# A change to a kernel

A Trainium2 kernel in raw Bass. Each change is traced through the code before it is run; then its result is given, and at the end why.

## The inputs

From the reference program:

~~~python
kernel_name = 'mk_xattn_ffn_d2_seqx_r8_725ac4'
~~~

The reference program's inputs, by name, type and shape:

~~~text
x: float32 [4, 512, 128]
ctx_1024: float32 [4, 32, 128]
mask_BxS2_bf0: bool [4, 32]
L0_xattn_Wq: float32 [128, 128]
L0_xattn_bq: float32 [128]
L0_xattn_Wk: float32 [128, 128]
L0_xattn_bk: float32 [128]
L0_xattn_Wv: float32 [128, 128]
L0_xattn_bv: float32 [128]
L0_xattn_Wo: float32 [128, 128]
L0_xattn_bo: float32 [128]
L0_ffn_w_red: float32 [128, 16]
L0_ffn_wg: float32 [8, 16]
L0_ffn_W1: float32 [8, 128, 256]
L0_ffn_b1: float32 [8, 256]
L0_ffn_W2: float32 [8, 256, 128]
L0_ffn_b2: float32 [8, 128]
L1_xattn_Wq: float32 [128, 128]
L1_xattn_bq: float32 [128]
L1_xattn_Wk: float32 [128, 128]
L1_xattn_bk: float32 [128]
L1_xattn_Wv: float32 [128, 128]
L1_xattn_bv: float32 [128]
L1_xattn_Wo: float32 [128, 128]
L1_xattn_bo: float32 [128]
L1_ffn_gate_w: float32 [16, 128]
L1_ffn_gate_bias: float32 [16]
L1_ffn_w1: float32 [16, 96, 128]
L1_ffn_w2: float32 [16, 128, 96]
L1_ffn_w3: float32 [16, 96, 128]
L1_ffn_ws1: float32 [96, 128]
L1_ffn_ws2: float32 [128, 96]
L1_ffn_ws3: float32 [96, 128]
~~~

## The kernel

This version passes the check below. Parts that the changes do not touch are left out, as marked.

~~~python
from contextlib import ExitStack
import concourse.bass as bass
from concourse import mybir
F32 = mybir.dt.float32
F32R = mybir.dt.float32r
BF16 = mybir.dt.bfloat16
U8 = mybir.dt.uint8
ALU = mybir.AluOpType
ACT = mybir.ActivationFunctionType
AX = mybir.AxisListType.X
P = 128
C = 128
B = 4
TPB = 4
NT = B * TPB
CH = TPB * P
KV = 32
H1 = 16
D1 = C // H1
E0 = 8
R0 = 16
G0 = 16
E1 = 16
I1 = 96
R1 = E1 * I1 // P
NG = 4
TOPG = 2
TOPK = 4
SCALE = 2.5
EPS = 1e-5
BIG = 1e30
LAG = 2
CTX_COLS, W_COLS = B * KV, 4 * C
(STATS, NORM, XT, SCORES, SOFTMAX, ATTN_T, OUT, NORM2, XT2, LOGITS, GATES, GATES_T, BIAS2) = ITEMS = range(13)
LINKS0 = 14
PACK_A = {"ident": P, "ctxT": B * KV, "attn0_w": 4 * C, "cols": 6, "order8": E0, "bo0": C}
PACK_B = {"attn1_w": 4 * C, "b1col": R0, "gate1T": E1, "gbias": E1, "blk": H1, "below": NG * NG, "bo1": C}
def xattn_moe_kernel(nc, a, out):
    with ExitStack() as ctx:
        def sb(name, shape, dt=F32):
            return ctx.enter_context(nc.sbuf_tensor(name, shape, dt))
        def sem(name):
            return ctx.enter_context(nc.semaphore(name))
        bank = [ctx.enter_context(nc.psum_tensor(f"bank{i}", [P, 512], F32)) for i in range(8)]
# ... lines 45 to 47 left out
        def part(buf, widths, name):
            at = 0
            for n, w in widths.items():
                if n == name:
                    return buf[:, at:at + w]
                at += w
# ... lines 54 to 73 left out
        gu1f = wf[:, :].rearrange("p (w n) -> p w n", w=2)
# ... lines 75 to 79 left out
        gu1h = sb("gu1h", [C, 2, R1 * P + I1], F32R)
        gu1l = sb("gu1l", [C, 2, R1 * P + I1], F32R)
# ... lines 82 to 110 left out
        st = sb("st", [P, 2, TPB, 6])
        mv = sb("mv", [P, 2, TPB, 2])
        ve = sb("ve", [P, 2, TPB])
        rstd = sb("rstd", [P, 2, TPB])
        xn = sb("xn", [P, 2, TPB, C])
        xT = sb("xT", [C, 2, CH])
        s0 = sb("s0", [P, TPB, KV])
        m0 = sb("m0", [P, TPB])
        z0 = sb("z0", [P, TPB])
        attn0 = sb("attn0", [P, TPB, KV])
        aT0 = sb("aT0", [KV, CH])
        lg0 = sb("lg0", [P, TPB, E0])
        lt0 = sb("lt0", [P, TPB, E0])
        oh0 = sb("oh0", [P, TPB, E0])
        gate0 = sb("gate0", [P, TPB, 2, E0])
        gateh0 = sb("gateh0", [P, TPB, E0], F32R)
        act = sb("act", [P, 4, 512])
        hm = sb("hm", [P, 4, 512])
        Vblk = hm[:, :, :].rearrange("p b (h k) -> p b h k", h=H1)
        sel1f = act[0:2 * E1, :, :].rearrange("p a n -> p (a n)")[:, 0:R1 * P].rearrange("p (r n) -> p r n", r=R1)
        aT1 = act[:, 0:2, :].rearrange("p a (g n) -> p a g n", g=4)
        qT = act[:, 2:4, :]
        sc1 = sb("sc1", [P, 2, H1, KV])
        at1 = sb("at1", [P, 2, H1, KV])
        an1 = sb("an1", [P, 2, H1, KV])
        sel0f = an1[0:2 * E0, :, :, :].rearrange("p a h k -> p (a h k)").rearrange("p (e n) -> p e n", e=E0)
        mx1 = sb("mx1", [P, 2, H1])
        z1 = sb("z1", [P, 2, H1])
        rz1 = sb("rz1", [P, 2, H1])
        sg = sb("sg", [P, NT, E1])
        sbs = sb("sbs", [P, NT, E1])
# ... lines 142 to 191 left out
        s.guh_ready = sem("guh_ready")
        s.gul_ready = sem("gul_ready")
# ... lines 194 to 215 left out
        s.hm_ready = sem("hm_ready")
        s.hm_used = sem("hm_used")
        s.o_added = sem("o_added")
        s.q_mm = sem("q_mm")
        s.qT_ready = sem("qT_ready")
# ... lines 221 to 232 left out
        s.sg_ready = sem("sg_ready")
# ... lines 234 to 247 left out
        s.ln_rstd = [sem(f"ln_rstd{k}") for k in range(4)]
        s.xn_ready = [sem(f"xn_ready{k}") for k in range(4)]
        s.tr_ready = [sem(f"tr_ready{k}") for k in range(4)]
        s.xT_ready = [sem(f"xT_ready{k}") for k in range(4)]
# ... lines 252 to 255 left out
        block = ctx.enter_context(nc.Block())
        def tiles(buf, b):
            return buf[:, bass.ds(b * TPB, TPB)]
        def chunk(buf, b):
            return buf[:, bass.ds(b * CH, CH)]
        def cut(buf, r):
            return buf[:, r * P:(r + 1) * P]
        def quarters(n):
            return bank[n][:, :].rearrange("p (j c) -> p j c", j=TPB)
        def over(col, width):
            return col.unsqueeze(2).broadcast_to([P, col.shape[1], width])
        def rows_of(row, n):
            return row.unsqueeze(1).broadcast_to([P, n, row.shape[1]])
        def side(r, last_chunk):
            return [r - 1] if 1 <= r <= len(ITEMS) and not last_chunk else []
        def starts(i, first):
            b, off = divmod(i - first, TPB)
            return [b] if off == 0 and 0 <= b < B else []
        QUERY, LN3, ADD, LN4, T4, LG4 = -1, -2, 7, 8, 9, 10
        LATE = {0: "add", 1: "norm", 2: "transpose", 3: "logits", 4: "scores", 5: "groups", 6: "pick", 7: "gates", 9: "turn"}
        REST = range(1, B)
        @block.sync
        def _(sp):
            sp.dma_start(tiles(x, 0), x_dram[0]).then_inc(s.ld_x[0], 16)
            sp.dma_start(pack_a[:, :], a["pack_a"]).then_inc(s.ld_a, 16)
            sp.dma_start(pack_b[:, :], a["pack_b"]).then_inc(s.ld_b, 16)
            for b in range(1, B):
                sp.dma_start(tiles(x, b), x_dram[b]).then_inc(s.ld_x[b], 16)
            sp.dma_start(w2_0[:, :, :], a["w2_0"]).then_inc(s.ld_w2_0, 16)
            sp.dma_start(w2_1[:, :, :], a["w2_1"]).then_inc(s.ld_w2_1, 16)
            sp.dma_start(ws2[:, :], a["ws2"]).then_inc(s.ld_w2_1, 16)
            sp.wait_ge(s.w1l_ready, 4)
            sp.dma_start(gu1f, a["gu1"]).then_inc(s.ld_gu, 16)
            for b in range(B):
                sp.wait_ge(s.o_added1, b + 1)
                sp.dma_start(out_dram[b], tiles(x, b)).then_inc(s.stored, 16)
            sp.wait_ge(s.stored, 16 * B)
        @block.scalar
        def _(act_e):
# ... lines 295 to 298 left out
            act_e.dma_start(mask8[:, :], a["mask"].broadcast_to([P, B * KV])).then_inc(s.ld_mask, 16)
            def copy_xT(k, b, n):
                act_e.wait_ge(s.tr_ready[k], b + 1)
                nc.scalar.copy(xT[:, k % 2, :], bank[n][:, :]).then_inc(s.xT_ready[k], 1)
            def round_xT(k, b):
                act_e.wait_ge(s.xT_ready[k], b + 1)
                nc.scalar.copy(chunk(xTh, b), xT[:, k % 2, :]).then_inc(s.xTh_ready[k], 1)
            def item(n, b):
                if n == XT:
                    copy_xT(0, b, 5)
                elif n == SCORES:
                    act_e.wait_ge(s.s0_shifted, b + 1)
                    nc.scalar.activation(s0[:, :, :], s0[:, :, :], ACT.Exp).then_inc(s.exp0_ready, 1)
                elif n == ATTN_T:
                    act_e.wait_ge(s.aT0_mm, b + 1)
                    nc.scalar.copy(aT0[:, :], bank[7][0:KV, :]).then_inc(s.aT0_ready, 1)
                elif n == XT2:
                    copy_xT(1, b, 6)
                    round_xT(1, b)
                elif n == LOGITS:
                    act_e.wait_ge(s.lt0_ready, b + 1)
                    nc.scalar.activation(lt0[:, :, :], lt0[:, :, :], ACT.Exp).then_inc(s.ex0_ready, 1)
                elif n == GATES_T:
                    act_e.wait_ge(s.gT0_mm, b + 1)
                    nc.scalar.copy(gTs[:, :], bank[5][0:2 * E0, :]).then_inc(s.gTs_ready, 1)
                    act_e.wait_ge(s.gTs_ready, b + 1)
                    nc.scalar.copy(chunk(gT, b)[0:2 * E0], gTs[:, :]).then_inc(s.gT0_ready, 1)
# ... lines 326 to 354 left out
            act_e.wait_ge(s.ld_b, 16)
            def experts0(c, last_chunk=False):
                for r in range(R0):
                    act_e.wait_ge(s.h_ready, c * R0 + (r + 1))
                    if r >= 4:
                        act_e.wait_ge(s.hm_ready, c * R0 + (r - 3))
                    nc.scalar.activation(act[:, r % 4, :], bank[r % 2][:, :], ACT.Gelu,
                                         bias=b1col[:, r:r + 1]).then_inc(s.act_ready, 1)
                    for n in side(r, last_chunk):
                        item(n, c + 1)
            for c in range(B - 1):
                experts0(c)
            experts0(B - 1, last_chunk=True)
            def query(b):
                copy_xT(2, b, 6)
                act_e.wait_ge(s.q_mm, b + 1)
                if b >= 2:
                    act_e.wait_ge(s.s1_mm, TPB * (b - 1))
                nc.scalar.activation(qT[:, b % 2, :], bank[7][:, :], ACT.Identity, bias=bq1s[:, :],
                                     scale=float(D1) ** -0.5).then_inc(s.qT_ready, 1)
            def exp1(i):
                act_e.wait_ge(s.s1_shifted, i + 1)
                if i >= 2:
                    act_e.wait_ge(s.an1_ready, i - 1)
                nc.scalar.activation(at1[:, i % 2, :, :], sc1[:, i % 2, :, :], ACT.Exp).then_inc(s.exp1_ready, 1)
            def attn_copy(i):
                act_e.wait_ge(s.t1_mm, i + 1)
                if i >= 2:
                    act_e.wait_ge(s.av_mm, i - 1)
                nc.scalar.copy(aT1[:, i % 2, :, :], quarters(2 + i % 2)).then_inc(s.aT1_ready, 1)
            def logits1(b):
                act_e.wait_ge(s.lg1_mm, b + 1)
                nc.scalar.activation(tiles(sg, b), quarters(7)[:, :, 0:E1], ACT.Exp, scale=-1.0).then_inc(s.sg_ready, 1)
            def round_gu(n):
                w, q = divmod(n, 4)
                act_e.wait_ge(s.ld_gu, 16)
                width = (R1 * P + I1) // 4
                nc.scalar.copy(gu1h[:, w, q * width:(q + 1) * width], gu1f[:, w, q * width:(q + 1) * width]).then_inc(s.guh_ready, 1)
            query(0)
            for i in range(NT + 3):
                if 2 <= i < NT + 2:
                    attn_copy(i - 2)
                for b in starts(i, TPB + QUERY):
                    if b + 1 < B:
                        query(b + 1)
                if i < NT:
                    exp1(i)
                if i % 2 == 0 and i // 2 < 8:
                    round_gu(i // 2)
                for b in starts(i, T4):
                    copy_xT(3, b, 6)
                    round_xT(3, b)
                for b in starts(i, LG4):
                    logits1(b)
            def turn_copy(b, n):
                act_e.wait_ge(s.gT1_mm, b + 1)
                nc.scalar.copy(chunk(gT, b)[0:2 * E1], bank[n][0:2 * E1, :]).then_inc(s.gT1_ready, 1)
            turn_copy(0, 6)
            def experts1(c, first=False):
                for r in range(R1 + 1):
                    m = P if r < R1 else I1
                    act_e.wait_ge(s.h_ready1, c * (R1 + 1) + (r + 1))
                    if r >= 4:
                        act_e.wait_ge(s.hm_ready1, c * (R1 + 1) + (r - 3))
                    nc.scalar.activation(act[0:m, r % 4, :], bank[r % 2][0:m, :], ACT.Silu).then_inc(s.act_ready1, 1)
                    if first and LATE.get(r) == "transpose":
                        copy_xT(3, B - 1, 6)
                        round_xT(3, B - 1)
                    if first and LATE.get(r) == "logits":
                        logits1(B - 1)
                    if first and LATE.get(r) == "turn":
                        for b in REST:
                            turn_copy(b, 6 + (b + 1) % 2)
            experts1(0, first=True)
            with act_e.Fori(1, B) as c:
                experts1(c)
        @block.gpsimd
        def _(pool):
            n_step = [0]
            def step(ins):
                n_step[0] += 1
                ins.then_inc(s.pool_step, 1)
                pool.wait_ge(s.pool_step, n_step[0])
            def rstd_of(k, b):
                pool.wait_ge(s.ln_var[k], b + 1)
                pool.wait_ge(s.pool_step, 1)
                nc.gpsimd.tensor_scalar(ve[:, k % 2, :], mv[:, k % 2, :, 1], EPS, None, ALU.add).then_inc(s.ln_eps[k], 1)
                pool.wait_ge(s.ln_eps[k], b + 1)
                nc.gpsimd.tensor_tensor(rstd[:, k % 2, :], ve[:, k % 2, :], mhalf[:, 0:TPB], ALU.pow).then_inc(s.ln_rstd[k], 1)
            def low_half(k, b):
                pool.wait_ge(s.xTh_ready[k], b + 1)
                nc.gpsimd.tensor_tensor(chunk(xTl, b), xT[:, k % 2, :], chunk(xTh, b).bitcast(F32),
                                        ALU.subtract).then_inc(s.xTl_ready[k], 1)
            def low_w1(q):
                pool.wait_ge(s.w1h_ready, q + 1)
                nc.gpsimd.tensor_tensor(w1l[:, q * 512:(q + 1) * 512], w1f[:, q * 512:(q + 1) * 512],
                                        w1h[:, q * 512:(q + 1) * 512].bitcast(F32), ALU.subtract).then_inc(s.w1l_ready, 1)
            def block_diagonal(src, dst, b, ready):
                nc.gpsimd.tensor_tensor(dst[:, b, :, :], rows_of(src[:, b * KV:(b + 1) * KV], H1),
                                        over(blk, KV), ALU.mult).then_inc(ready, 1)
            step(nc.gpsimd.memset(mhalf[:, :], -0.5))
            step(nc.gpsimd.memset(R0w[:, :], 0.0))
            step(nc.gpsimd.memset(R1w[:, :], 0.0))
            rstd_of(0, 0)
            nc.gpsimd.memset(gT[:, :].bitcast(F32), 0.0).then_inc(s.cleared, 1)
            nc.gpsimd.memset(sel1[:, :, :].bitcast(F32), 0.0).then_inc(s.cleared, 1)
            pool.wait_ge(s.wgss_ready, 1)
            step(nc.gpsimd.tensor_scalar(wgss[:, :], wgss[:, :], 1e-8, None, ALU.max))
            nc.gpsimd.tensor_tensor(wginv[:, :], wgss[:, :], mhalf[0:E0, 0:1], ALU.pow).then_inc(s.wginv_ready, 1)
            pool.wait_ge(s.ld_b, 16)
            pool.wait_ge(s.kv_ready, 4)
            for b in range(B):
                block_diagonal(vT1, Vblk, b, s.vblk_ready)
# ... lines 468 to 470 left out
            for q in range(1, 4):
                low_w1(q)
            nc.gpsimd.tensor_copy(R1w[:, 0:E1], gate1T).then_inc(s.r1_ready, 1)
            nc.gpsimd.tensor_scalar(bo16[:, :], bo1, 1.0 / H1, None, ALU.mult).then_inc(s.bo16_ready, 1)
            pool.wait_ge(s.bo16_ready, 1)
            for b in range(B):
                pool.wait_ge(s.v1_copied, b + 1)
                nc.gpsimd.tensor_tensor(V1[:, b, :, :], V1[:, b, :, :],
                                        bo16[:, :].unsqueeze(1).broadcast_to([P, 4, C]), ALU.add).then_inc(s.v1_ready, 1)
                block_diagonal(kT1, Kblk, b, s.kblk_ready)
            for b in range(1, B):
                rstd_of(0, b)
                rstd_of(1, b)
                low_half(1, b)
            pool.wait_ge(s.ld_mask, 16)
            for b in range(B):
                nc.gpsimd.tensor_scalar(maskrow[:, b, :, :], rows_of(mask8[:, b * KV:(b + 1) * KV], H1), -BIG / P, None,
                                        ALU.mult).then_inc(s.mask_ready, 1)
            rstd_of(2, 0)
            for i in range(NT + 3):
                if 1 <= i <= NT:
                    t = i - 1
                    pool.wait_ge(s.rz1_ready, t + 1)
                    if t >= 2:
                        pool.wait_ge(s.t1_mm, t - 1)
                    nc.gpsimd.tensor_tensor(an1[:, t % 2, :, :], at1[:, t % 2, :, :], over(rz1[:, t % 2, :], KV),
                                            ALU.mult).then_inc(s.an1_ready, 1)
                for b in starts(i, TPB + LN3):
                    if b + 1 < B:
                        rstd_of(2, b + 1)
                for b in starts(i, LN4):
                    rstd_of(3, b)
                for b in starts(i, T4):
                    low_half(3, b)
                if i % 2 == 0 and i // 2 < 8:
                    n = i // 2
                    w, q = divmod(n, 4)
                    width = (R1 * P + I1) // 4
                    own = slice(q * width, (q + 1) * width)
                    pool.wait_ge(s.guh_ready, n + 1)
                    nc.gpsimd.tensor_tensor(gu1l[:, w, own], gu1f[:, w, own], gu1h[:, w, own].bitcast(F32),
                                            ALU.subtract).then_inc(s.gul_ready, 1)
            rstd_of(3, B - 1)
            low_half(3, B - 1)
        @block.vector
        def _(v):
            n_link = [0]
            def step(ins):
                n_link[0] += 1
                ins.then_inc(s.dve_link, 1)
                v.wait_ge(s.dve_link, n_link[0])
            def statistics(k, b):
                xc = tiles(x, b)
                for j in range(TPB):
                    last = nc.vector.bn_stats(st[:, k % 2, j, :], xc[:, j, :])
                last.then_inc(s.ln_stats[k], 1)
                v.wait_ge(s.ln_stats[k], b + 1)
                for j in range(TPB):
                    last = nc.vector.bn_aggr(mv[:, k % 2, j, :], st[:, k % 2, j, :])
                last.then_inc(s.ln_var[k], 1)
            def normalise(k, b):
                xc = tiles(x, b)
                v.wait_ge(s.ln_rstd[k], b + 1)
                for j in range(TPB):
                    last = nc.vector.tensor_scalar(xn[:, k % 2, j, :], xc[:, j, :], mv[:, k % 2, j, 0:1],
                                                   rstd[:, k % 2, j:j + 1], ALU.subtract, ALU.mult)
                last.then_inc(s.xn_ready[k], 1)
            def add_to_x(b, n, ready, signal):
                v.wait_ge(ready, b + 1)
                nc.vector.tensor_tensor(tiles(x, b), tiles(x, b), quarters(n), ALU.add).then_inc(signal, 1)
                v.wait_ge(signal, b + 1)
            n_item = [0]
            def item_step(b, ins):
                n_item[0] += 1
                ins.then_inc(s.item_link, 1)
                v.wait_ge(s.item_link, b * LINKS0 + n_item[0])
            def item(n, b):
                if n == STATS:
                    n_item[0] = 0
                    statistics(0, b)
                elif n == NORM:
                    normalise(0, b)
                elif n == SCORES:
                    v.wait_ge(s.s0_mm, b + 1)
                    own = bass.ds(b * KV, KV)
                    item_step(b, nc.vector.tensor_tensor(s0[:, :, :], quarters(6)[:, :, own],
                                                         rows_of(s0bias[:, own], TPB), ALU.add))
                    item_step(b, nc.vector.tensor_reduce(m0[:, :], s0[:, :, :], AX, ALU.max))
                    nc.vector.tensor_tensor(s0[:, :, :], s0[:, :, :], over(m0[:, :], KV), ALU.subtract).then_inc(s.s0_shifted, 1)
                elif n == SOFTMAX:
                    v.wait_ge(s.exp0_ready, b + 1)
                    item_step(b, nc.vector.tensor_reduce(z0[:, :], s0[:, :, :], AX, ALU.add))
                    item_step(b, nc.vector.reciprocal(z0[:, :], z0[:, :]))
                    nc.vector.tensor_tensor(attn0[:, :, :], s0[:, :, :], over(z0[:, :], KV), ALU.mult).then_inc(s.attn0_ready, 1)
                elif n == OUT:
                    add_to_x(b, 5, s.out0_mm, s.x1_ready)
                    statistics(1, b)
                elif n == NORM2:
                    normalise(1, b)
                elif n == LOGITS:
                    v.wait_ge(s.lg0_mm, b + 1)
                    item_step(b, nc.vector.tensor_copy(lg0[:, :, :], quarters(7)[:, :, 0:E0]))
                    item_step(b, nc.vector.tensor_reduce(m0[:, :], lg0[:, :, :], AX, ALU.max))
                    nc.vector.tensor_tensor(lt0[:, :, :], lg0[:, :, :], over(m0[:, :], E0), ALU.subtract).then_inc(s.lt0_ready, 1)
                elif n == GATES:
                    item_step(b, nc.vector.tensor_tensor(oh0[:, :, :], lg0[:, :, :], over(m0[:, :], E0), ALU.is_equal))
                    item_step(b, nc.vector.tensor_tensor(oh0[:, :, :], oh0[:, :, :], rows_of(order8, TPB), ALU.mult))
                    item_step(b, nc.vector.tensor_reduce(m0[:, :], oh0[:, :, :], AX, ALU.max))
                    item_step(b, nc.vector.tensor_tensor(oh0[:, :, :], oh0[:, :, :], over(m0[:, :], E0), ALU.is_equal))
                    v.wait_ge(s.ex0_ready, b + 1)
                    item_step(b, nc.vector.tensor_reduce(z0[:, :], lt0[:, :, :], AX, ALU.add))
                    item_step(b, nc.vector.reciprocal(z0[:, :], z0[:, :]))
                    item_step(b, nc.vector.tensor_tensor(oh0[:, :, :], oh0[:, :, :], over(z0[:, :], E0), ALU.mult))
                    item_step(b, nc.vector.tensor_copy(gateh0[:, :, :], oh0[:, :, :]))
                    nc.vector.tensor_copy(gate0[:, :, 0, :], gateh0[:, :, :].bitcast(F32))
                    nc.vector.tensor_tensor(gate0[:, :, 1, :], oh0[:, :, :], gateh0[:, :, :].bitcast(F32),
                                            ALU.subtract).then_inc(s.gate0_ready, 1)
                    assert n_item[0] == LINKS0
                elif n == BIAS2:
                    add_to_x(b, 6, s.b2_mm, s.b2_added)
# ... lines 591 to 594 left out
            v.wait_ge(s.ld_a, 16)
            nc.vector.tensor_scalar(bqrep[:, :], ones[:, :], cols[:, 1:2], None, ALU.mult).then_inc(s.dve_const, 1)
            item(NORM, 0)
            v.wait_ge(s.ld_rows, 16)
# ... lines 599 to 602 left out
            v.wait_ge(s.wginv_ready, 1)
            nc.vector.tensor_scalar(wgn[:, :], wg_sb, wginv[:, 0:1], None, ALU.mult).then_inc(s.wgn_ready, 1)
            v.wait_ge(s.v0_mm, 1)
            nc.vector.tensor_tensor(V0[:, :, :], quarters(4)[0:KV], bo0[0:KV].unsqueeze(1).broadcast_to([KV, B, C]),
# ... lines 607 to 610 left out
            v.wait_ge(s.r0_mm, 1)
            v.wait_ge(s.ln_rstd[0], 1)
            nc.vector.tensor_copy(R0w[:, 0:E0], bank[4][:, P:P + E0]).then_inc(s.r0_ready, 1)
            for n in range(OUT, len(ITEMS)):
                item(n, 0)
            for b in range(1, B):
                v.wait_ge(s.ld_x[b], 16)
            def experts0(c, last_chunk=False):
                for r in range(R0):
                    v.wait_ge(s.act_ready, c * R0 + (r + 1))
                    v.wait_ge(s.e_ready, c * E0 + (r // 2 + 1))
                    if r >= 4:
                        v.wait_ge(s.hm_used, c * R0 + (r - 3))
                    nc.vector.tensor_tensor(hm[:, r % 4, :], act[:, r % 4, :], bank[2 + r // 2 % 2][:, :],
                                            ALU.mult).then_inc(s.hm_ready, 1)
                    for n in side(r, last_chunk):
                        item(n, c + 1)
                v.wait_ge(s.hm_used, c * R0 + R0)
                nc.vector.tensor_tensor(tiles(x, c), tiles(x, c), quarters(4), ALU.add).then_inc(s.o_added, 1)
            for c in range(B - 1):
                experts0(c)
            v.wait_ge(s.o_added, B - 1)
            statistics(2, 0)
            experts0(B - 1, last_chunk=True)
            v.wait_ge(s.o_added, B)
            normalise(2, 0)
            def shift(i):
                v.wait_ge(s.s1_mm, i + 1)
                scores = bank[i % 2][:, :].rearrange("p (h k) -> p h k", h=H1)
                nc.vector.tensor_reduce(mx1[:, i % 2, :], scores, AX, ALU.max).then_inc(s.mx1_ready, 1)
                v.wait_ge(s.mx1_ready, i + 1)
                if i >= 2:
                    v.wait_ge(s.exp1_ready, i - 1)
                nc.vector.tensor_tensor(sc1[:, i % 2, :, :], scores, over(mx1[:, i % 2, :], KV),
                                        ALU.subtract).then_inc(s.s1_shifted, 1)
            def total(i):
                v.wait_ge(s.exp1_ready, i + 1)
                nc.vector.tensor_reduce(z1[:, i % 2, :], at1[:, i % 2, :, :], AX, ALU.add).then_inc(s.z1_ready, 1)
                v.wait_ge(s.z1_ready, i + 1)
                nc.vector.reciprocal(rz1[:, i % 2, :], z1[:, i % 2, :]).then_inc(s.rz1_ready, 1)
            def add_attention(b):
                v.wait_ge(s.av_mm, TPB * (b + 1))
                nc.vector.tensor_tensor(tiles(x, b), tiles(x, b), quarters(4 + b % 2), ALU.add).then_inc(s.x3_ready, 1)
                v.wait_ge(s.x3_ready, b + 1)
            def route_scores(t0, t1):
                t, n = slice(t0, t1), t1 - t0
                step(nc.vector.tensor_scalar(sg[:, t, :], sg[:, t, :], 1.0, None, ALU.add))
                step(nc.vector.reciprocal(sg[:, t, :], sg[:, t, :]))
                step(nc.vector.tensor_tensor(sbs[:, t, :], sg[:, t, :], rows_of(gbias, n), ALU.add))
                pairs = sbs[:, t, :].rearrange("p t (g u w) -> p (t g u) w", g=NG, w=2)
                pr_t = pr[:, :, t0 * NG:t1 * NG, :]
                nc.vector.tensor_tensor(pr_t[:, 0, :, :].rearrange("p n u -> p (n u)"), pairs[:, :, 0], pairs[:, :, 1], ALU.max)
                step(nc.vector.tensor_tensor(pr_t[:, 1, :, :].rearrange("p n u -> p (n u)"), pairs[:, :, 0], pairs[:, :, 1],
                                             ALU.min))
                g4 = [gq[:, i, t, :].rearrange("p t g -> p (t g)") for i in range(4)]
                nc.vector.tensor_tensor(g4[0], pr_t[:, 0, :, 0], pr_t[:, 0, :, 1], ALU.max)
                nc.vector.tensor_tensor(g4[1], pr_t[:, 0, :, 0], pr_t[:, 0, :, 1], ALU.min)
                step(nc.vector.tensor_tensor(g4[2], pr_t[:, 1, :, 0], pr_t[:, 1, :, 1], ALU.max))
                step(nc.vector.tensor_tensor(g4[3], g4[1], g4[2], ALU.max))
                step(nc.vector.tensor_tensor(gs[:, t, :].rearrange("p t g -> p (t g)"), g4[0], g4[3], ALU.add))
# ... lines 671 to 684 left out
            def route_pick(t0, t1):
# ... lines 686 to 699 left out
                step(nc.vector.tensor_tensor(src[:, t, :], src[:, t, :], over(thr[:, t], E1), ALU.is_le))
                step(nc.vector.tensor_tensor(rb[:, t, :], rb[:, t, :], src[:, t, :], ALU.mult))
                step(nc.vector.tensor_tensor(ra[:, t, :], ra[:, t, :], rb[:, t, :], ALU.add))
            def route_gates(t0, t1):
                t = slice(t0, t1)
                step(nc.vector.tensor_tensor(ra[:, t, :], ra[:, t, :], sg[:, t, :], ALU.mult))
                step(nc.vector.tensor_reduce(thr[:, t], ra[:, t, :], AX, ALU.add))
                step(nc.vector.tensor_scalar(thr[:, t], thr[:, t], 1e-20, None, ALU.add))
                step(nc.vector.reciprocal(thr[:, t], thr[:, t]))
                step(nc.vector.tensor_scalar(thr[:, t], thr[:, t], SCALE, None, ALU.mult))
                step(nc.vector.tensor_tensor(ra[:, t, :], ra[:, t, :], over(thr[:, t], E1), ALU.mult))
                step(nc.vector.tensor_copy(gateh1[:, t, :], ra[:, t, :]))
                nc.vector.tensor_copy(gate1[:, t, 0, :], gateh1[:, t, :].bitcast(F32))
                nc.vector.tensor_tensor(gate1[:, t, 1, :], ra[:, t, :], gateh1[:, t, :].bitcast(F32),
                                        ALU.subtract).then_inc(s.gate1_ready, 1)
            for i in range(NT + 3):
                if i < NT:
                    shift(i)
                for b in starts(i, TPB + LN3):
                    if b + 1 < B:
                        statistics(2, b + 1)
                if 1 <= i <= NT:
                    total(i - 1)
                for b in starts(i, TPB + LN3):
                    if b + 1 < B:
                        normalise(2, b + 1)
                for b in starts(i, ADD):
                    add_attention(b)
                for b in starts(i, LN4):
                    statistics(3, b)
                    normalise(3, b)
                if i == LG4 + 1:
                    v.wait_ge(s.sg_ready, 1)
                    route_scores(0, TPB)
                if i == LG4 + 2:
                    route_groups(0, TPB)
                if i == LG4 + 3:
                    route_pick(0, TPB)
                if i == LG4 + 4:
                    route_gates(0, TPB)
            def experts1(c, first=False):
                for r in range(R1 + 1):
                    m = P if r < R1 else I1
                    v.wait_ge(s.act_ready1, c * (R1 + 1) + (r + 1))
                    if r >= 4:
                        v.wait_ge(s.hm_used1, c * (R1 + 1) + (r - 3))
                    if r < R1:
                        nc.vector.tensor_tensor(act[:, r % 4, :], act[:, r % 4, :], bank[2 + r % 2][:, :],
                                                ALU.mult).then_inc(s.prod_ready1, 1)
                        v.wait_ge(s.prod_ready1, c * R1 + (r + 1))
                        v.wait_ge(s.e_ready1, c * R1 + (r + 1))
                        nc.vector.tensor_tensor(hm[:, r % 4, :], act[:, r % 4, :], bank[5][:, :],
                                                ALU.mult).then_inc(s.hm_ready1, 1)
                    else:
                        nc.vector.tensor_tensor(hm[0:m, r % 4, :], act[0:m, r % 4, :], bank[2 + r % 2][0:m, :],
                                                ALU.mult).then_inc(s.hm_ready1, 1)
                    late = LATE.get(r) if first else None
                    if late == "add":
                        statistics(3, B - 1)
                    elif late == "norm":
                        normalise(3, B - 1)
                    elif late == "scores":
                        v.wait_ge(s.sg_ready, B)
                        route_scores(TPB, NT)
                    elif late == "groups":
                        route_groups(TPB, NT)
                    elif late == "pick":
                        route_pick(TPB, NT)
                    elif late == "gates":
                        route_gates(TPB, NT)
                v.wait_ge(s.hm_used1, c * (R1 + 1) + (R1 + 1))
                nc.vector.tensor_tensor(tiles(x, c), tiles(x, c), quarters(4), ALU.add).then_inc(s.o_added1, 1)
            add_attention(B - 1)
            experts1(0, first=True)
            with v.Fori(1, B) as c:
                experts1(c)
        @block.tensor
        def _(pe):
            def mm(dst, lhsT, rhs, start=True, stop=True):
                return nc.tensor.matmul(dst, lhsT, rhs, start=start, stop=stop, skip_group_check=True)
            def split_mm(dst, wh, wl, xh, xl):
                mm(dst, wh, xh, start=True, stop=False)
                mm(dst, wh, xl, start=False, stop=False)
                return mm(dst, wl, xh, start=False, stop=True)
            def transposes(k, b, n):
                pe.wait_ge(s.xn_ready[k], b + 1)
                for j in range(TPB):
                    last = nc.tensor.transpose(quarters(n)[:, j, :], xn[:, k % 2, j, :], ident)
                last.then_inc(s.tr_ready[k], 1)
            def item(n, b):
                if n == XT:
                    transposes(0, b, 5)
                elif n == SCORES:
                    pe.wait_ge(s.xT_ready[0], b + 1)
                    for j in range(TPB):
                        last = mm(quarters(6)[:, j, :], cut(xT[:, 0, :], j), A0[:, :])
                    last.then_inc(s.s0_mm, 1)
                elif n == ATTN_T:
                    pe.wait_ge(s.attn0_ready, b + 1)
                    for j in range(TPB):
                        last = nc.tensor.transpose(quarters(7)[0:KV, j, :], attn0[:, j, :], ident)
                    last.then_inc(s.aT0_mm, 1)
                elif n == OUT:
                    pe.wait_ge(s.aT0_ready, b + 1)
                    for j in range(TPB):
                        mm(quarters(5)[:, j, :], cut(xT[:, 0, :], j), attn0_w[:, 3, :], stop=False)
                        last = mm(quarters(5)[:, j, :], cut(aT0, j), V0[:, bass.ds(b, 1), :].rearrange("p o c -> p (o c)"),
                                  start=False)
                    last.then_inc(s.out0_mm, 1)
                elif n == XT2:
                    transposes(1, b, 6)
                elif n == LOGITS:
                    pe.wait_ge(s.xT_ready[1], b + 1)
                    for j in range(TPB):
                        last = mm(quarters(7)[:, j, :], cut(xT[:, 1, :], j), R0w[:, :])
                    last.then_inc(s.lg0_mm, 1)
                elif n == GATES_T:
                    pe.wait_ge(s.gate0_ready, b + 1)
                    for j in range(TPB):
                        last = nc.tensor.transpose(quarters(5)[0:2 * E0, j, :], gate0[:, j, :, :].rearrange("p u e -> p (u e)"),
                                                   ident)
                    last.then_inc(s.gT0_mm, 1)
                elif n == BIAS2:
                    pe.wait_ge(s.gTs_ready, b + 1)
                    for j in range(TPB):
                        last = mm(quarters(6)[:, j, :], cut(gTs, j), b2_sb)
                    last.then_inc(s.b2_mm, 1)
            def values1(b):
                pe.wait_ge(s.vblk_ready, b + 1)
                for g in range(4):
                    last = mm(quarters(b)[:, g, :], Vblk[:, b, 4 * g:4 * g + 4, :], attn1_w[:, 3, :])
                last.then_inc(s.v1_mm, 1)
# ... lines 832 to 867 left out
            pe.wait_ge(s.ld_w2_0, 16)
            def experts0(c, last_chunk=False):
                pe.wait_ge(s.xTl_ready[1], c + 1)
                pe.wait_ge(s.gT0_ready, c + 1)
                for r in range(R0 + LAG):
                    if r < R0:
                        if r % 4 == 0:
                            pe.wait_ge(s.w1l_ready, r // 4 + 1)
                        if r >= 2:
                            pe.wait_ge(s.act_ready, c * R0 + (r - 1))
                        if r >= 4 and r % 2 == 0:
                            pe.wait_ge(s.hm_ready, c * R0 + (r - 2))
                        split_mm(bank[r % 2][:, :], cut(w1h, r), cut(w1l, r), chunk(xTh, c), chunk(xTl, c))\
                            .then_inc(s.h_ready, 1)
                        if r % 2 == 0:
                            mm(bank[2 + r // 2 % 2][:, :], sel0[:, r // 2, :], chunk(gT, c)[0:2 * E0])\
                                .then_inc(s.e_ready, 1)
                    if r >= LAG:
                        q = r - LAG
                        pe.wait_ge(s.hm_ready, c * R0 + (q + 1))
                        for j in range(TPB):
                            last = mm(quarters(4)[:, j, :], hm[:, q % 4, j * P:(j + 1) * P], w2_0[:, q, :],
                                      start=(q == 0 and j == 0), stop=(q == R0 - 1))
                        last.then_inc(s.hm_used, 1)
                    for n in side(r, last_chunk):
                        item(n, c + 1)
            for c in range(B - 1):
                experts0(c)
            experts0(B - 1, last_chunk=True)
            def queries(b):
                if b:
                    pe.wait_ge(s.xT_ready[2], b)
                if b >= 3:
                    pe.wait_ge(s.xT_ready[3], b - 2)
                transposes(2, b, 6)
                pe.wait_ge(s.xT_ready[2], b + 1)
                if b:
                    pe.wait_ge(s.qT_ready, b)
                if b >= 3:
                    pe.wait_ge(s.sg_ready, b - 2)
                mm(bank[7][:, :], attn1_w[:, 1, :], xT[:, 0, :]).then_inc(s.q_mm, 1)
            def scores(i):
                b = i // TPB
                pe.wait_ge(s.qT_ready, b + 1)
                if i >= 2:
                    pe.wait_ge(s.s1_shifted, i - 1)
                mm(bank[i % 2][:, :], qT[:, b % 2, (i % TPB) * P:(i % TPB + 1) * P],
                   Kblk[:, b, :, :].rearrange("p h k -> p (h k)"), stop=False)
                pe.wait_ge(s.mask_ready, b + 1)
                mm(bank[i % 2][:, :], onesb[:, :], maskrow[:, b, :, :].rearrange("p h k -> p (h k)"), start=False)\
                    .then_inc(s.s1_mm, 1)
            def attn_transposes(i):
                pe.wait_ge(s.an1_ready, i + 1)
                if i >= 2:
                    pe.wait_ge(s.aT1_ready, i - 1)
                for g in range(4):
                    last = nc.tensor.transpose(quarters(2 + i % 2)[:, g, :],
                                               an1[:, i % 2, 4 * g:4 * g + 4, :].rearrange("p h k -> p (h k)"), ident)
                last.then_inc(s.t1_mm, 1)
            def attn_values(i):
                b, j = i // TPB, i % TPB
                pe.wait_ge(s.aT1_ready, i + 1)
                if j == 0 and b >= 2:
                    pe.wait_ge(s.x3_ready, b - 1)
                for g in range(4):
                    last = mm(quarters(4 + b % 2)[:, j, :], aT1[:, i % 2, g, :], V1[:, b, g, :],
                              start=(g == 0), stop=(g == 3))
                last.then_inc(s.av_mm, 1)
            def logits1(b):
                pe.wait_ge(s.xT_ready[3], b + 1)
                for j in range(TPB):
                    last = mm(quarters(7)[:, j, :], cut(xT[:, 1, :], j), R1w[:, :])
                last.then_inc(s.lg1_mm, 1)
            def turn_gates(b, n):
                for j in range(TPB):
                    last = nc.tensor.transpose(quarters(n)[0:2 * E1, j, :],
                                               gate1[:, TPB * b + j, :, :].rearrange("p u e -> p (u e)"), ident)
                last.then_inc(s.gT1_mm, 1)
            pe.wait_ge(s.o_added, B)
            pe.wait_ge(s.kblk_ready, B)
            pe.wait_ge(s.v1_ready, B)
            pe.wait_ge(s.r1_ready, 1)
            queries(0)
            for i in range(NT + 3):
                if i < NT:
                    scores(i)
                if 2 <= i < NT + 2:
                    attn_transposes(i - 2)
                if i >= 3:
                    attn_values(i - 3)
                for b in starts(i, TPB + QUERY):
                    if b + 1 < B:
                        queries(b + 1)
                for b in starts(i, T4):
                    if b + 2 < B:
                        pe.wait_ge(s.xT_ready[2], b + 3)
                    transposes(3, b, 6)
                for b in starts(i, LG4):
                    if b + 2 < B:
                        pe.wait_ge(s.qT_ready, b + 3)
                    logits1(b)
            pe.wait_ge(s.gate1_ready, 1)
            turn_gates(0, 6)
            pe.wait_ge(s.x3_ready, B)
            pe.wait_ge(s.gul_ready, 8)
            pe.wait_ge(s.ld_w2_1, 32)
            def experts1(c, first=False):
                base = c * (R1 + 1)
                pe.wait_ge(s.xTl_ready[3], c + 1)
                pe.wait_ge(s.gT1_ready, c + 1)
                for r in range(R1 + 1 + LAG):
                    if r <= R1:
                        m = P if r < R1 else I1
                        rows = slice(r * P, r * P + m)
                        if r >= 2:
                            pe.wait_ge(s.hm_ready1, base + (r - 1))
                        for w in range(2):
                            last = split_mm(bank[2 * w + r % 2][0:m, :], gu1h[:, w, rows], gu1l[:, w, rows],
                                            chunk(xTh, c), chunk(xTl, c))
                        last.then_inc(s.h_ready1, 1)
# ... lines 988 to 1005 left out
                    elif late == "turn":
                        pe.wait_ge(s.gate1_ready, 2)
                        pe.wait_ge(s.sg_ready, B)
                        for b in REST:
                            if b == B - 1:
# ... lines 1011 to 1015 left out
def kernel(x, ctx_1024, mask_BxS2_bf0, L0_xattn_Wq, L0_xattn_bq, L0_xattn_Wk, L0_xattn_bk, L0_xattn_Wv, L0_xattn_bv,
# ... lines 1017 to 1022 left out
    def up(*parts):
        return np.stack([np.asarray(q) for q in parts], axis=1)
    def rows(v, n=P):
        return np.broadcast_to(np.asarray(v).reshape(1, -1), (n, np.asarray(v).size))
    def pack(widths, parts):
        return np.concatenate([np.asarray(parts[n]).reshape(P, w) for n, w in widths.items()], axis=1)
# ... lines 1029 to 1045 left out
    arrays = {
# ... lines 1047 to 1049 left out
        "rows16": np.concatenate([np.asarray(L0_ffn_w_red).T, wg16, np.tile(np.asarray(L0_ffn_b2), (2, 1))], axis=1),
        "mask": np.asarray(mask_BxS2_bf0).reshape(1, B * KV),
        "sel0": np.broadcast_to(np.tile(np.eye(E0, dtype=np.float32), (2, 1))[:, :, None], (2 * E0, E0, P)),
        "sel1": np.tile(np.repeat(np.eye(E1, dtype=np.float32), I1, axis=1), (2, 1)).reshape(2 * E1, R1, P),
# ... lines 1054 to 1062 left out
    aps = {k[3:]: nc.dram_tensor(k, v.shape, mybir.dt.from_np(v.dtype), kind="ExternalInput").ap()
           for k, v in arrays.items()}
    out = nc.dram_tensor("out_x", (B, CH, C), F32, kind="ExternalOutput").ap()
# ... lines 1066 to 1069 left out
~~~

## The check

Each version is built for the chip and then run in the instruction-level simulator with its race detector on. The run must end, and the outputs must be finite and agree with the reference within bounds. A version can fail by a data race, a semaphore race, a deadlock, NaN or inf, wrong values, a read of memory that it has not written, or a refusal by the build. The simulator fills memory that was never written with NaN and refuses most reads of bytes that still belong to an earlier tile.

## Change 1, to the kernel above

~~~diff
--- before.py
+++ after.py
@@ -271,7 +271,8 @@
         def starts(i, first):
             b, off = divmod(i - first, TPB)
             return [b] if off == 0 and 0 <= b < B else []
-        QUERY, LN3, ADD, LN4, T4, LG4 = -1, -2, 7, 8, 9, 10
+        LN3, T3, QUERY, ADD, LN4, T4, LG4 = 0, 1, 2, 7, 8, 9, 10
+        T3_FIRST, QUERY_FIRST = 4, 7
         LATE = {0: "add", 1: "norm", 2: "transpose", 3: "logits", 4: "scores", 5: "groups", 6: "pick", 7: "gates", 9: "turn"}
         REST = range(1, B)
         @block.sync
@@ -362,11 +363,14 @@
                                          bias=b1col[:, r:r + 1]).then_inc(s.act_ready, 1)
                     for n in side(r, last_chunk):
                         item(n, c + 1)
-            for c in range(B - 1):
-                experts0(c)
-            experts0(B - 1, last_chunk=True)
+                    if last_chunk:
+                        if r == T3_FIRST:
+                            copy_xT(2, 0, 6)
+                        if r == QUERY_FIRST:
+                            query(0)
+                        if r % 2 == 0:
+                            round_gu(r // 2)
             def query(b):
-                copy_xT(2, b, 6)
                 act_e.wait_ge(s.q_mm, b + 1)
                 if b >= 2:
                     act_e.wait_ge(s.s1_mm, TPB * (b - 1))
@@ -390,17 +394,20 @@
                 act_e.wait_ge(s.ld_gu, 16)
                 width = (R1 * P + I1) // 4
                 nc.scalar.copy(gu1h[:, w, q * width:(q + 1) * width], gu1f[:, w, q * width:(q + 1) * width]).then_inc(s.guh_ready, 1)
-            query(0)
+            for c in range(B - 1):
+                experts0(c)
+            experts0(B - 1, last_chunk=True)
             for i in range(NT + 3):
                 if 2 <= i < NT + 2:
                     attn_copy(i - 2)
-                for b in starts(i, TPB + QUERY):
+                if i < NT:
+                    exp1(i)
+                for b in starts(i, T3):
+                    if b + 1 < B:
+                        copy_xT(2, b + 1, 6)
+                for b in starts(i, QUERY):
                     if b + 1 < B:
                         query(b + 1)
-                if i < NT:
-                    exp1(i)
-                if i % 2 == 0 and i // 2 < 8:
-                    round_gu(i // 2)
                 for b in starts(i, T4):
                     copy_xT(3, b, 6)
                     round_xT(3, b)
@@ -445,6 +452,19 @@
                 pool.wait_ge(s.xTh_ready[k], b + 1)
                 nc.gpsimd.tensor_tensor(chunk(xTl, b), xT[:, k % 2, :], chunk(xTh, b).bitcast(F32),
                                         ALU.subtract).then_inc(s.xTl_ready[k], 1)
+            def normalise(k, b):
+                pool.wait_ge(s.ln_rstd[k], b + 1)
+                for j in range(TPB):
+                    last = nc.gpsimd.tensor_scalar(xn[:, k % 2, j, :], tiles(x, b)[:, j, :], mv[:, k % 2, j, 0:1],
+                                                   rstd[:, k % 2, j:j + 1], ALU.subtract, ALU.mult)
+                last.then_inc(s.xn_ready[k], 1)
+            def low_gu(n):
+                w, q = divmod(n, 4)
+                width = (R1 * P + I1) // 4
+                own = slice(q * width, (q + 1) * width)
+                pool.wait_ge(s.guh_ready, n + 1)
+                nc.gpsimd.tensor_tensor(gu1l[:, w, own], gu1f[:, w, own], gu1h[:, w, own].bitcast(F32),
+                                        ALU.subtract).then_inc(s.gul_ready, 1)
             def low_w1(q):
                 pool.wait_ge(s.w1h_ready, q + 1)
                 nc.gpsimd.tensor_tensor(w1l[:, q * 512:(q + 1) * 512], w1f[:, q * 512:(q + 1) * 512],
@@ -487,6 +507,9 @@
                 nc.gpsimd.tensor_scalar(maskrow[:, b, :, :], rows_of(mask8[:, b * KV:(b + 1) * KV], H1), -BIG / P, None,
                                         ALU.mult).then_inc(s.mask_ready, 1)
             rstd_of(2, 0)
+            normalise(2, 0)
+            for n in range(8):
+                low_gu(n)
             for i in range(NT + 3):
                 if 1 <= i <= NT:
                     t = i - 1
@@ -495,22 +518,17 @@
                         pool.wait_ge(s.t1_mm, t - 1)
                     nc.gpsimd.tensor_tensor(an1[:, t % 2, :, :], at1[:, t % 2, :, :], over(rz1[:, t % 2, :], KV),
                                             ALU.mult).then_inc(s.an1_ready, 1)
-                for b in starts(i, TPB + LN3):
+                for b in starts(i, LN3):
                     if b + 1 < B:
                         rstd_of(2, b + 1)
+                        normalise(2, b + 1)
                 for b in starts(i, LN4):
                     rstd_of(3, b)
+                    normalise(3, b)
                 for b in starts(i, T4):
                     low_half(3, b)
-                if i % 2 == 0 and i // 2 < 8:
-                    n = i // 2
-                    w, q = divmod(n, 4)
-                    width = (R1 * P + I1) // 4
-                    own = slice(q * width, (q + 1) * width)
-                    pool.wait_ge(s.guh_ready, n + 1)
-                    nc.gpsimd.tensor_tensor(gu1l[:, w, own], gu1f[:, w, own], gu1h[:, w, own].bitcast(F32),
-                                            ALU.subtract).then_inc(s.gul_ready, 1)
             rstd_of(3, B - 1)
+            normalise(3, B - 1)
             low_half(3, B - 1)
         @block.vector
         def _(v):
@@ -633,7 +651,6 @@
             statistics(2, 0)
             experts0(B - 1, last_chunk=True)
             v.wait_ge(s.o_added, B)
-            normalise(2, 0)
             def shift(i):
                 v.wait_ge(s.s1_mm, i + 1)
                 scores = bank[i % 2][:, :].rearrange("p (h k) -> p h k", h=H1)
@@ -713,21 +730,17 @@
                 nc.vector.tensor_tensor(gate1[:, t, 1, :], ra[:, t, :], gateh1[:, t, :].bitcast(F32),
                                         ALU.subtract).then_inc(s.gate1_ready, 1)
             for i in range(NT + 3):
+                if 1 <= i <= NT:
+                    total(i - 1)
                 if i < NT:
                     shift(i)
-                for b in starts(i, TPB + LN3):
+                for b in starts(i, LN3):
                     if b + 1 < B:
                         statistics(2, b + 1)
-                if 1 <= i <= NT:
-                    total(i - 1)
-                for b in starts(i, TPB + LN3):
-                    if b + 1 < B:
-                        normalise(2, b + 1)
                 for b in starts(i, ADD):
                     add_attention(b)
                 for b in starts(i, LN4):
                     statistics(3, b)
-                    normalise(3, b)
                 if i == LG4 + 1:
                     v.wait_ge(s.sg_ready, 1)
                     route_scores(0, TPB)
@@ -756,8 +769,6 @@
                     late = LATE.get(r) if first else None
                     if late == "add":
                         statistics(3, B - 1)
-                    elif late == "norm":
-                        normalise(3, B - 1)
                     elif late == "scores":
                         v.wait_ge(s.sg_ready, B)
                         route_scores(TPB, NT)
@@ -891,20 +902,13 @@
                         last.then_inc(s.hm_used, 1)
                     for n in side(r, last_chunk):
                         item(n, c + 1)
-            for c in range(B - 1):
-                experts0(c)
-            experts0(B - 1, last_chunk=True)
+                    if last_chunk:
+                        if r == T3_FIRST:
+                            transposes(2, 0, 6)
+                        if r == QUERY_FIRST:
+                            queries(0)
             def queries(b):
-                if b:
-                    pe.wait_ge(s.xT_ready[2], b)
-                if b >= 3:
-                    pe.wait_ge(s.xT_ready[3], b - 2)
-                transposes(2, b, 6)
                 pe.wait_ge(s.xT_ready[2], b + 1)
-                if b:
-                    pe.wait_ge(s.qT_ready, b)
-                if b >= 3:
-                    pe.wait_ge(s.sg_ready, b - 2)
                 mm(bank[7][:, :], attn1_w[:, 1, :], xT[:, 0, :]).then_inc(s.q_mm, 1)
             def scores(i):
                 b = i // TPB
@@ -927,6 +931,8 @@
             def attn_values(i):
                 b, j = i // TPB, i % TPB
                 pe.wait_ge(s.aT1_ready, i + 1)
+                if i == 0:
+                    pe.wait_ge(s.o_added, B)
                 if j == 0 and b >= 2:
                     pe.wait_ge(s.x3_ready, b - 1)
                 for g in range(4):
@@ -943,11 +949,12 @@
                     last = nc.tensor.transpose(quarters(n)[0:2 * E1, j, :],
                                                gate1[:, TPB * b + j, :, :].rearrange("p u e -> p (u e)"), ident)
                 last.then_inc(s.gT1_mm, 1)
-            pe.wait_ge(s.o_added, B)
+            for c in range(B - 1):
+                experts0(c)
+            experts0(B - 1, last_chunk=True)
             pe.wait_ge(s.kblk_ready, B)
             pe.wait_ge(s.v1_ready, B)
             pe.wait_ge(s.r1_ready, 1)
-            queries(0)
             for i in range(NT + 3):
                 if i < NT:
                     scores(i)
@@ -955,16 +962,17 @@
                     attn_transposes(i - 2)
                 if i >= 3:
                     attn_values(i - 3)
-                for b in starts(i, TPB + QUERY):
+                for b in starts(i, T3):
+                    if b + 1 < B:
+                        transposes(2, b + 1, 6)
+                for b in starts(i, QUERY):
                     if b + 1 < B:
                         queries(b + 1)
                 for b in starts(i, T4):
-                    if b + 2 < B:
-                        pe.wait_ge(s.xT_ready[2], b + 3)
+                    pe.wait_ge(s.xT_ready[2], B)
                     transposes(3, b, 6)
                 for b in starts(i, LG4):
-                    if b + 2 < B:
-                        pe.wait_ge(s.qT_ready, b + 3)
+                    pe.wait_ge(s.qT_ready, B)
                     logits1(b)
             pe.wait_ge(s.gate1_ready, 1)
             turn_gates(0, 6)
~~~

### Trace

1. The diff, hunk by hunk.
- Schedule constants: LN3, T3, QUERY, ADD, LN4, T4, LG4 = 0, 1, 2, 7, 8, 9, 10; new `T3_FIRST, QUERY_FIRST = 4, 7`.
- Scalar `experts0`: in the last chunk, `copy_xT(2, 0, 6)` at r=4 (bank 6, xT slot 0), `query(0)` at r=7 (bank 7, qT), `round_gu(r // 2)` at even r (gu1f, gu1h, `guh_ready`). `query` loses its copy_xT.
- Scalar main loop: exp1 comes earlier, copy_xT(2, b+1) sits at T3 and query at QUERY; round_gu leaves.
- Pool: new `normalise` (xn, x, mv, rstd, `xn_ready`) and `low_gu` (gu1l, `gul_ready`); normalise(2, ·) and normalise(3, ·) run there, low_gu before the loop.
- Vector: all normalise(2/3) calls leave, and total(i-1) precedes shift(i).
- Tensor: `transposes(2, 0, 6)` and `queries(0)` enter `experts0`; four waits leave `queries`; `o_added` moves into `attn_values`; the T4 and LG4 waits become `B`.

2. Names. `query`, `round_gu` and `queries` are called inside `experts0`, which is defined before them, but the calls `experts0(c)` now follow those definitions. All resolve.

3. Pool normalise(2, 0): are operands legal and ordered? xn, x, mv and rstd are SBUF, so GpSimd may touch them. mv comes from Vector's `ln_var[2]`, awaited in `rstd_of`; rstd is awaited through `ln_rstd[2]`. Slot 0 of xn was last read by transposes(0, 3), during c=2. Vector reaches `statistics(2, 0)` only after `v.wait_ge(s.o_added, B - 1)`, which needs all of chunk 2's `hm_used`; its items (OUT, BIAS2 of chunk 3) also waited on later PE results. Ordered by `pool.wait_ge(s.ln_var[k], b + 1)`. The x chunk 0 values had their o_added.

4. PE at r=4 of c=3: transposes(2, 0, 6) writes bank 6. The last reader was Vector's BIAS2 add of b=3, which precedes statistics(2, 0) on Vector with a wait on `b2_added`. The chain ln_var, ln_rstd, xn_ready closes it. Can it deadlock? Pool needs mask, w1, V1 and rstd_of(1, 3) work first, all fed before c=3, and nothing in that prefix waits on chunk 3. No cycle.

5. Bank 7 at r=7: its last reader was Vector's LOGITS copy for b=3, which lies before statistics(2, 0) as well. `pe.wait_ge(s.xT_ready[2], b + 1)` covers both the xT read and, through the chain, that bank.

6. The destination of query(0). `qT = act[:, 2:4, :]` is untouched by the diff, so qT[:, 0, :] is act[:, 2, :]. Before the change query(0) ran after all Gelu work, when the act slots were free. Now the Scalar order in c=3 is: r=6 Gelu into act[:, 2], r=7 Gelu into act[:, 3], query(0) into act[:, 2], r=8 Gelu into act[:, 0], and so on.

7. Question: has Vector finished reading act[:, 2] for r=6 before query(0) writes it? The read is `nc.vector.tensor_tensor(hm[:, r % 4, :], act[:, r % 4, :], ...)` with r=6, which brings `hm_ready` to 48+7 = 55. Scalar's own waits: at r=7, `act_e.wait_ge(s.hm_ready, c * R0 + (r - 3))` is hm_ready ≥ 52, the r=3 product. query(0) adds `q_mm` ≥ 1; b is 0, so the `s1_mm` wait is skipped.

8. What stands behind q_mm? PE at r=7 waits act_ready ≥ 48+6 = 54, has waited hm_ready ≥ 48+4 = 52 at r=6, and in the LAG part, q=5, waits hm_ready ≥ 54. Then queries(0) waits xT_ready[2] ≥ 1, from the r=4 Scalar copy. The highest value of hm_ready implied is 54, the r=5 product. The r=6 product needs 55. The round_gu copies wait only on `ld_gu`. So Vector's r=6 read of act[:, 2] and Scalar's qT write are unordered. The engines have separate streams that only semaphores join, as the Trainium skill's architecture page states. This is a data race.

9. Suppose the read happened to win. The next Gelu on slot 2 is r=10, then r=14. Those overwrite the query projection on the same engine. scores(0) on PE waits `qT_ready` ≥ 1, already met, after the q=15 wait hm_ready ≥ 64, so it reads act[:, 2, 0:128] holding the r=14 Gelu output. Scores of batch 0 are therefore wrong on every schedule. If instead the write came first, the r=6 product would also be corrupt.

10. Remaining loop places. query(1) at i=2 writes act slot 3, after all Gelu work; PE passed hm_ready ≥ 64 before scores, so that slot is free. transposes(2, 1) at i=1 rewrites bank 6, whose reader finished by xT_ready[2] ≥ 1 in queries(0). At i=9, PE issues transposes(2, 3), then waits xT_ready[2] ≥ 4; Scalar at i=9 does copy_xT(2, 3) first, then copy_xT(3, 0), so no cycle. At i=10 queries(3) precedes the wait qT_ready ≥ 4, and Scalar's query(3) waits s1_mm ≥ 8, long met.

11. xn slot 0 in the loop: Pool's normalise(2, 1) at i=0 waits ln_var[2] ≥ 2, signalled after Vector's shift(0), hence after s1_mm ≥ 1 and after PE's transposes(2, 0). Bank 4 is protected by `pe.wait_ge(s.o_added, B)` at i=0 of attn_values. Banks 0 to 3 are free because PE's last LAG step waited hm_ready ≥ 64.

12. gu1f shares wf; the DMA waits `w1l_ready` ≥ 4, and Scalar waits `ld_gu`. Pool's low_gu(0..7) waits guh_ready up to 8, reached at Scalar r=14. That needs nothing Pool produces after normalise(2, 0). experts1, route_groups and route_pick are partly left out and are not relied on.

13. Weighing. At least two faults come from one alias: the unordered write of act[:, 2] against Vector's r=6 read in chunk 3, and the certain overwrite of qT by r=10 and r=14. The race is met first in program order, and no wait supplies hm_ready 55. The race detector is expected to stop the version there; wrong values would follow if it did not.

Verdict before the run: it fails with a data race (chance of passing: 2 in 100).

### Result

The version failed with a data race.

~~~text
RaceCondition: Single-core race (core 0)
WRITE(act) without proper synchronization with prior op READ(act) which is DVE instruction #255, but this WRITE is only synchronized with DVE instructions through #254.
Prior Instruction I-1388 : DVE TensorTensor wait:S[hm_used]>=51 out=[dt.float32@hm_set+1024:[[2048, 128], [1, 512]]] in=[dt.float32@act_set+1024:[[2048, 128], [1, 512]], dt.float32@bank3_set:[[512, 128], [1, 512]]] op=AluOpType.mult  update:S[hm_ready]++1
Current Instruction I-338 : ACT Activation wait:S[q_mm]>=1 out=[dt.float32@act_set+1024:[[2048, 128], [1, 512]]] in=[dt.float32@bank7_set:[[512, 128], [1, 512]], dt.float32@bq1s_set:[[1, 128], [1, 1]], 0.3535533905932738, 0] func=ActivationFunctionType.Identity  update:S[qT_ready]++1
~~~

## Trying a fix

Steps 6 to 9 found it. I-338 is Scalar's `query(0)` writing `act[:, 2]`; I-1388, DVE #255, is the r=6 product raising `hm_ready` to 55, while only #254 is covered. The write must follow the last Gelu and `hm_ready` 64; a separate buffer needs unprinted space totals.

~~~diff
--- before.py
+++ after.py
@@ -367,6 +367,4 @@
                         if r == T3_FIRST:
                             copy_xT(2, 0, 6)
-                        if r == QUERY_FIRST:
-                            query(0)
                         if r % 2 == 0:
                             round_gu(r // 2)
@@ -398,4 +396,6 @@
                 experts0(c)
             experts0(B - 1, last_chunk=True)
+            act_e.wait_ge(s.hm_ready, B * R0)
+            query(0)
             for i in range(NT + 3):
                 if 2 <= i < NT + 2:
~~~

At `hm_ready` 64 Vector has read all four slots of `act`, and no Gelu of `experts0` follows, so `qT` stays intact; `query(1)` gains the same cover. The projection remains at r=7 and bank 7 keeps it until Scalar reads it. Vector reaches 64 without `qT_ready`, so no cycle forms. The moved Pool normalisations and the omitted lines remain the main risk of a hidden second fault. Chance of passing: 84 in 100.

The patched version passed the check.

The pass confirms that Scalar's write of `act[:, 2]` now follows Vector's last read of it, and no second fault showed; the patched version was not run on a chip. The patch cures the fault but gives up `query(0)` during the Gelus; the PE projection stays at r=7. The forecast's "`query(1)` gains the same cover" is loose: its `q_mm` wait already implied `hm_ready` 64. For slot 2 alone, 63 would do.

## Why change 1 failed

A write into shared bytes has to be ordered after another engine's earlier reads of them, by its own wait or by a chain of waits, and its data has to be used before the next write there. The Trainium skill's architecture page says that engines synchronise only through semaphores, so a chip may corrupt the product. It would also read a wrong query, because later Gelus overwrite it in Scalar's own stream (not run). Before the change, `query(0)` followed all of Scalar's `experts0`, and PE held `pe.wait_ge(s.o_added, B)` before `queries(0)`.

The trace in hindsight. The forecast was right. Step 6 decided it by resolving the alias, and steps 7 and 8 by counting what the waits imply.

Step 9's second fault, slot 2 overwritten at r=10 and r=14 before `scores(0)` reads it, was not reached by the failing run. The patched version does not have it, since `query(0)` now follows the last Gelu of `experts0`. A wait for 55 at the old place would have cured the race and left this fault.

The pass also showed no race or deadlock in the bank, `xn` and wait changes of steps 3 to 5 and 10 to 12. Pool's `normalise(3, b)` was listed in step 1 but never traced; the pass covers it in the simulator only.

To carry over. When a call moves into an earlier phase, resolve each buffer it writes to its base tensor. Then compare the semaphore value its waits imply with the value signalled by the last earlier read of those bytes on each other engine, and check whether a later write there precedes the new data's use.
